# A change to a kernel

A Trainium2 kernel in raw Bass. Each change is traced through the code before it is run; then its result is given, and at the end why.

## The inputs

The reference program's inputs, by name, type and shape:

~~~text
r_strength: float32 [512, 4, 4]
r_x: float32 [512, 256]
L0_rec_er_W1: float32 [256, 256]
L0_rec_er_b1: float32 [256]
L0_rec_er_g1: float32 [256]
L0_rec_er_be1: float32 [256]
L0_rec_er_W2: float32 [2048, 256]
L0_rec_er_b2: float32 [2048]
L0_rec_ei_W1: float32 [256, 256]
L0_rec_ei_b1: float32 [256]
L0_rec_ei_g1: float32 [256]
L0_rec_ei_be1: float32 [256]
L0_rec_ei_W2: float32 [2048, 256]
L0_rec_ei_b2: float32 [2048]
L0_rec_Wq_r: float32 [512, 512]
L0_rec_bq_r: float32 [512]
L0_rec_Wq_i: float32 [512, 512]
L0_rec_bq_i: float32 [512]
L0_rec_Wk_r: float32 [512, 512]
L0_rec_bk_r: float32 [512]
L0_rec_Wk_i: float32 [512, 512]
L0_rec_bk_i: float32 [512]
L0_rec_Wv_r: float32 [512, 512]
L0_rec_bv_r: float32 [512]
L0_rec_Wv_i: float32 [512, 512]
L0_rec_bv_i: float32 [512]
L0_rec_Wo_r: float32 [512, 512]
L0_rec_bo_r: float32 [512]
L0_rec_Wo_i: float32 [512, 512]
L0_rec_bo_i: float32 [512]
L0_rec_int_Wr: float32 [4, 512, 512]
L0_rec_int_Wi: float32 [4, 512, 512]
L0_rec_meas_Mr: float32 [512, 512]
L0_rec_meas_Mi: float32 [512, 512]
L0_rec_post_W: float32 [512, 512]
L0_rec_post_b: float32 [512]
L0_rec_post_g: float32 [512]
L0_rec_post_be: float32 [512]
~~~

## The kernel

This version passes the check below. Parts that the changes do not touch are left out, as marked.

~~~python
from contextlib import ExitStack
import concourse.bass as bass
from concourse import mybir
ALU = mybir.AluOpType
ACT = mybir.ActivationFunctionType
AX = mybir.AxisListType
F32 = mybir.dt.float32
BF16 = mybir.dt.bfloat16
P = 128
B, IN, HID, D, N, OUT, H = 512, 256, 256, 512, 4, 512, 8
HALVES = 2
HB = B // HALVES
BT = B // P
KH = HID // P
KD = D // P
C = H // 2
G = HB // 32
BANKS = 8
SLOTS = 3
SLOT = 2048
DW = 3
AHEAD = 2
TINY = 1e-37
EPS = 1e-5
SCALE = (D // H) ** -0.5
def timeline():
    steps = [("enc",), ("encT",)]
    for h in range(HALVES):
# ... lines 29 to 39 left out
        steps += [("value", h, 0), ("score", h, 3)]
        steps += [("value", h, g) for g in range(1, 4)]
        steps += [("softmax", h)]
        steps += [("value", h, g) for g in range(4, G)]
# ... lines 44 to 54 left out
def tiles_of(step):
# ... lines 56 to 60 left out
    if s == "nodes":
        out = []
        for n in (2 * a[1], 2 * a[1] + 1):
            for dp in range(2):
                out += [(("nodes", a[0], 0, n, dp), "sr_ready", 2), (("nodes", a[0], 1, n, dp), "si_ready", 1)]
        return out
    if s == "qk":
        out = []
        for np_ in range(2):
            for mat, sem, k in (("kr", "qk_by_act", 2), ("ki", "qk_by_dve", 2), ("qr", "qk_by_act", 4), ("qi", "qk_by_dve", 4)):
                out.append((("qk", *a, np_, mat), sem, k))
# ... lines 72 to 74 left out
    if s == "value":
        return [(("value", *a, 0), "vr_ready", 1), (("value", *a, 1), "vi_ready", 1)]
# ... lines 77 to 92 left out
def loads_of(step):
    s, a = step[0], step[1:]
    if s == "nodes":
        return [("W2", 0, a[1]), ("W2", 1, a[1])]
    if s == "qk":
        return [("Wqk", a[1])]
    if s == "value" and a[1] == 0:
        return [("Wv", 0), ("Wv", 1)]
    if s == "attn_out" and a[1] == 0:
        return [("Wo", 0), ("Wo", 1)]
    if s == "inter":
        return [("Wint", a[1], a[2])]
    if s == "meas" and a[0] == 0:
        return [("M", 0), ("M", 1)]
    if s == "post" and a[0] == 0:
        return [("Wp",)]
    return []
def build(nc, out, xT, w1, w2r, w2i, wqk, wvr, wvi, wor, woi, wint, mr, mi, wp, cols, rows, ident, mask, strength):
    steps = timeline()
    number, emptied, counts = {}, {}, {}
    last_tile = {}
    for st in steps:
        for key, sem, k in tiles_of(st):
# ... lines 116 to 119 left out
    loads, load_at = [], {}
    for st in steps:
        for ld in loads_of(st):
# ... lines 123 to 125 left out
    last_use = []
    for st, ld in loads:
        if ld[0] == "Wv":
            last_use.append(("value", st[1], G - 1))
        elif ld[0] == "Wo":
# ... lines 131 to 133 left out
    units, unit_at = [], {}
    for st in steps:
# ... lines 136 to 140 left out
    with ExitStack() as ctx:
        def sb(name, shape, dt=F32):
            return ctx.enter_context(nc.sbuf_tensor(name, shape, dt))
        ps = [ctx.enter_context(nc.psum_tensor(f"bank{i}", [P, 512], F32)) for i in range(BANKS)]
        sems = {}
        def sem(name):
            if name not in sems:
                sems[name] = ctx.enter_context(nc.semaphore(name))
            return sems[name]
        ring = sb("ring", [P, SLOTS, SLOT])
        dw = sb("dw", [P, DW, 1024])
        X = sb("X", [P, 12288])
        Y = sb("Y", [P, 8192])
        T = sb("T", [P, 72 * 256])
        hT = sb("hT", [P, 2, KH, B])
        sq = sb("sq", [P, 2, 512])
        diag = sb("diag", [P, G, 32])
        col = sb("col", [P, cols.shape[1]])
# ... lines 159 to 161 left out
        ones = sb("ones", [P, 2])
# ... lines 163 to 165 left out
        Q = X[:, 0:8192].rearrange("p (u h v q) -> p u h v q", u=2, h=2, v=2)
        K = X[:, 8192:12288].rearrange("p (u h q) -> p u h q", u=2, h=2)
        A = X[:].rearrange("p (r k n b) -> p r k n b", r=3, k=KD, n=N)
        S = Y[:].rearrange("p (e k q) -> p e k q", e=2, k=KD)
        S_node = Y[:].rearrange("p (e k g n b) -> p e k n g b", e=2, k=KD, g=G, n=N)
        MX = Y[:].rearrange("p (r c q) -> p r c q", r=2, c=C)
        def A_rows(r, k, rh):
            return A[:, r, k, :, rh * P:(rh + 1) * P].rearrange("p n (g b) -> p n g b", g=4)
        def t(kb, size):
            return T[:, kb * 256:kb * 256 + size]
        V = t(0, 8192).rearrange("p (g c f) -> p g c f", g=G, c=C)
        PR = t(32, 4096).rearrange("p (u q b) -> p u q b", u=4, q=32)
# ... lines 178 to 190 left out
        U = t(44, 2048).rearrange("p (r n b) -> p r n b", r=2, n=N)
# ... lines 192 to 203 left out
        ssq = t(24, 2048).rearrange("p (r q) -> p r q", r=2)
        ssq1 = t(32, 1024).rearrange("p (k b) -> p k b", k=KD)
# ... lines 206 to 213 left out
        bcol = {}
        at = 0
        for name, k in (("b2r", 16), ("b2i", 16), ("bqr", 4), ("bqi", 4), ("bkr", 4), ("bki", 4), ("bvr", 4),
                        ("bvi", 4), ("bor", 4), ("boi", 4), ("gr", 2), ("ber", 2), ("gi", 2), ("bei", 2)):
            bcol[name] = at
            at += k
        def bias(name, j, lo=0, hi=P):
            return col[lo:hi, bcol[name] + j:bcol[name] + j + 1]
        def slot(st, ld):
            return ring[:, load_at[(st, ld)] % SLOTS, :]
        def unit(*key):
            return dw[:, unit_at[key] % DW, :]
        def bank(key):
            return ps[number[key] % BANKS][:, :]
        def full(eng, key):
            eng.wait_ge(sem("tile_full"), number[key] + 1)
        def read_of(eng, key):
            s, n = emptied[number[key]]
            eng.wait_ge(sem(s), n)
        NV, NA, NP, NR = 18, 3, 7, 3
        sup_index = lambda h, et: h * KD + et
        def superposed(eng, tiles):
            eng.wait_ge(sem("sup_v"), NV * tiles)
            eng.wait_ge(sem("sup_p"), NP * tiles)
            eng.wait_ge(sem("sup_r"), NR * tiles)
        def weighted(eng, dst, k, up):
            o = (0, 3, 5)[k - 1]
            s_ij = st_bc[:, k:k + 5 * (3 - k) + 1:5, :] if up else st_bc[:, 4 * k:4 * k + 5 * (3 - k) + 1:5, :]
            return eng.tensor_tensor(dst[:, k:N] if up else dst[:, 0:N - k], cc[:, o:o + N - k, :], s_ij, ALU.mult)
        def weighted_sum(eng, h, et, r, name, before):
            z = prod[:, r]
            eng.tensor_tensor(z, RI2[h][et][:, r], Wt[:], ALU.mult).then_inc(sem(name), 1)
            eng.wait_ge(sem(name), before + 1)
            eng.tensor_tensor(z[:, 0:2], z[:, 0:2], z[:, 2:4], ALU.add).then_inc(sem(name), 1)
            eng.wait_ge(sem(name), before + 2)
            eng.tensor_tensor(SUP2[h][:, r, et], z[:, 0], z[:, 1], ALU.add).then_inc(sem(name), 1)
        def ssum(eng, h, et):
            ks = slice(0, KD) if et is None else slice(et, et + 1)
            s2 = ssum2[h]
            if h:
                full(eng, ("inter", h, KD - 1, 1, 2))
                superposed(eng, sup_index(h, et) + 1)
            eng.tensor_tensor(s2[:, ks], SUP2[h][:, 0, ks], SUP2[h][:, 1, ks], ALU.add).then_inc(sem("ssum_ready"), 1)
        block = ctx.enter_context(nc.Block())
        @block.sync
        def _(sp):
            sp.dma_start(w1s, w1).then_inc(sem("in_enc"), 16)
            sp.dma_start(b1s, rows[0:1, 0:512].to_broadcast([P, 512])).then_inc(sem("in_b1"), 16)
            sp.dma_start(col[:], cols).then_inc(sem("in_const"), 16)
            sp.dma_start(idn[:], ident).then_inc(sem("in_const"), 16)
            sp.dma_start(msk[:], mask).then_inc(sem("in_const"), 16)
            src = {"W2": lambda e, np_: (w2r, w2i)[e][:, np_, :], "Wqk": lambda c: wqk[:, c, :],
                   "Wv": lambda r: (wvr, wvi)[r], "Wo": lambda r: (wor, woi)[r],
                   "Wint": lambda et, np_: wint[:, et, np_, :], "M": lambda r: (mr, mi)[r], "Wp": lambda: wp}
            for n, (st, ld) in enumerate(loads):
                if n >= SLOTS:
                    sp.wait_ge(sem("tile_full"), last_tile[last_use[n - SLOTS]] + 1)
                    if last_use[n - SLOTS][0] == "inter":
                        sp.wait_ge(sem("dw_ready"), max(v for k, v in unit_at.items() if k[0] == last_use[n - SLOTS]) + 1)
                sp.dma_start(ring[:, n % SLOTS, :], src[ld[0]](*ld[1:])).then_inc(sem(f"slot{n % SLOTS}"), 16)
        @block.tensor
        def _(pe):
            seen = set()
            def begin(key):
                n = number[key]
                if n >= BANKS:
                    s, k = emptied[n - BANKS]
                    pe.wait_ge(sem(s), k)
            def norm(h):
                key = ("norm", h)
                begin(key)
                pe.wait_ge(sem("supsq_ready"), h + 1)
                for bt in range(2):
                    for k in range(KD):
                        mm = pe.matmul(bank(key)[:, 2 * bt:2 * bt + 2], ssq1[:, k, bt * P:(bt + 1) * P], ones[:, 0:2],
                                       start=k == 0, stop=k == KD - 1)
                mm.then_inc(sem("tile_full"), 1)
            def measure(h, op, q, ks, w):
                if q == 2 and h == 0:
                    pe.wait_ge(sem("dw_ready"), unit_at[(("meas", 0), op)] + 1)
                for k in ks:
                    for o in range(2):
                        if q < 2:
                            lhs, rhs = w[q][:, k, (2 * op + o) * P:(2 * op + o + 1) * P], SUP2[h][:, q, k, :]
                        else:
                            lhs = unit(("meas", 0), op).rearrange("p (k o) -> p k o", k=KD)[:, k, o * P:(o + 1) * P]
                            rhs = ssum2[h][:, k, :]
                        mm = pe.matmul(bank(("meas", h, op, q))[:, o * HB:(o + 1) * HB], lhs, rhs,
                                       start=k == 0 and o == 0, stop=k == KD - 1 and o == 1)
                if KD - 1 in ks:
                    mm.then_inc(sem("tile_full"), 1)
            def weights(st, ld):
                n = load_at[(st, ld)]
                if n not in seen:
                    seen.add(n)
                    pe.wait_ge(sem(f"slot{n % SLOTS}"), 16 * (n // SLOTS + 1))
                return slot(st, ld)
            for st in steps:
# ... lines 312 to 321 left out
                        mm.then_inc(sem("tile_full"), 1)
# ... lines 323 to 330 left out
                        mm.then_inc(sem("tile_full"), 1)
                if s == "nodes":
                    h, np_ = a
                    pe.wait_ge(sem("h_ready"), 4 * (2 * h + 2))
                    for n in (0, 1):
                        for dp in range(2):
                            for e in range(2):
# ... lines 338 to 340 left out
                                for d in range(2):
                                    for k in range(KH):
                                        d0 = (2 * dp + d) * P
                                        mm = pe.matmul(bank(key)[:, d * HB:(d + 1) * HB], w[:, k, n, d0:d0 + P],
                                                       hT[:, e, k, h * HB:(h + 1) * HB], start=k == 0, stop=k == KH - 1)
                                mm.then_inc(sem("tile_full"), 1)
                if s == "qk":
                    h, c = a
                    w = weights(st, ("Wqk", c)).rearrange("p (m k d) -> p m k d", m=4, k=KD)
                    if c == 0:
                        read_of(pe, ("nodes", h, 0, 3, 1))
                        read_of(pe, ("nodes", h, 1, 3, 1))
                    for np_ in range(2):
                        for mat, e in ((2, 0), (3, 1), (0, 0), (1, 1)):
                            key = ("qk", h, c, np_, ("qr", "qi", "kr", "ki")[mat])
                            begin(key)
                            for k in range(KD):
                                mm = pe.matmul(bank(key), w[:, mat, k, :], S[:, e, k, np_ * 512:(np_ + 1) * 512],
                                               start=k == 0, stop=k == KD - 1)
                            mm.then_inc(sem("tile_full"), 1)
                if s == "score":
# ... lines 362 to 364 left out
                    for g in range(G):
                        key = ("score", h, c, g)
                        begin(key)
                        for x in range(2):
                            mm = pe.matmul(bank(key)[:, x * 256:(x + 1) * 256], K[:, c % 2, x, g * P:(g + 1) * P],
                                           Q[:, c % 2, x, :, g * P:(g + 1) * P], start=True, stop=True)
                        mm.then_inc(sem("tile_full"), 1)
                if s == "value":
                    h, g = a
                    for e in range(2):
                        key = ("value", h, g, e)
                        begin(key)
                        w = weights(("value", h, 0), ("Wv", e)).rearrange("p (k f) -> p k f", k=KD)
                        for k in range(KD):
                            mm = pe.matmul(bank(key), S[:, e, k, g * P:(g + 1) * P], w[:, k, :],
                                           start=k == 0, stop=k == KD - 1)
                        mm.then_inc(sem("tile_full"), 1)
                if s == "mix":
                    h, gp = a
                    read_of(pe, ("value", h, 2 * gp + 1, 0))
                    read_of(pe, ("value", h, 2 * gp + 1, 1))
                    pe.wait_ge(sem("prob_by_pool"), h * G // 2 + gp + 1)
                    pe.wait_ge(sem("prob_by_dve"), h * G // 2 + gp + 1)
                    for c in range(C):
                        key = ("mix", h, gp, c)
# ... lines 390 to 396 left out
                        mm.then_inc(sem("tile_full"), 1)
# ... lines 398 to 410 left out
                            mm.then_inc(sem("tile_full"), 1)
# ... lines 412 to 429 left out
                        mm.then_inc(sem("tile_full"), 1)
# ... lines 431 to 451 left out
                if s == "post":
# ... lines 453 to 455 left out
                    for bt in range(2):
                        key = ("post", h, bt)
                        begin(key)
                        for k in range(KD):
                            mm = pe.matmul(bank(key), amp2[h].rearrange("p (k b) -> p k b", k=KD)[:, k, bt * P:(bt + 1) * P], w[:, k, :], start=k == 0, stop=k == KD - 1)
                        mm.then_inc(sem("tile_full"), 1)
        @block.scalar
        def _(act):
            act.dma_start(xs[:], xT).then_inc(sem("in_x"), 16)
            act.wait_ge(sem("in_const"), 48)
            for st in steps:
                s, a = st[0], st[1:]
                if s == "enc":
# ... lines 469 to 479 left out
                if s == "nodes":
# ... lines 481 to 483 left out
                    for n in (2 * np_, 2 * np_ + 1):
                        for dp in range(2):
                            key = ("nodes", h, 0, n, dp)
                            full(act, key)
                            for d in range(2):
                                act.activation(S_node[:, 0, 2 * dp + d, n], bank(key)[:, d * HB:(d + 1) * HB].rearrange("p (g b) -> p g b", g=G), ACT.Identity,
                                               bias=bias("b2r", 4 * n + 2 * dp + d)).then_inc(sem("sr_ready"), 1)
                if s == "qk":
# ... lines 492 to 494 left out
                    for np_ in range(2):
# ... lines 496 to 499 left out
                        u = c % 2
                        act.activation(K[0:64, u, 0, nn], src[0:64], ACT.Identity, bias=bias("bkr", c, 0, 64)).then_inc(sem("qk_by_act"), 1)
                        act.activation(K[64:128, u, 1, nn], src[64:128], ACT.Identity, bias=bias("bkr", c, 64, 128)).then_inc(sem("qk_by_act"), 1)
                        key = ("qk", h, c, np_, "qr")
                        full(act, key)
                        src = bank(key)
                        act.activation(Q[0:64, u, 0, 0, nn], src[0:64], ACT.Identity, bias=bias("bqr", c, 0, 64)).then_inc(sem("qk_by_act"), 1)
                        act.activation(Q[64:128, u, 0, 1, nn], src[0:64], ACT.Identity, bias=ncol[0:64, c:c + 1], scale=-1.0).then_inc(sem("qk_by_act"), 1)
                        act.activation(Q[64:128, u, 1, 0, nn], src[64:128], ACT.Identity, bias=bias("bqr", c, 64, 128)).then_inc(sem("qk_by_act"), 1)
                        act.activation(Q[0:64, u, 1, 1, nn], src[64:128], ACT.Identity, bias=ncol[64:128, c:c + 1], scale=-1.0).then_inc(sem("qk_by_act"), 1)
                if s == "score":
                    h, c = a
                    if h and c == 0:
                        act.wait_ge(sem("r_ready"), 2 * KD * h)
                    for g in range(G):
                        i = (h * C + c) * G + g
                        full(act, ("score", h, c, g))
                        if i >= 2:
                            act.wait_ge(sem("diag_ready"), i - 1)
                        act.activation(sq[:, i % 2, :], bank(("score", h, c, g)), ACT.Square).then_inc(sem("sq_ready"), 1)
                if s == "value":
                    h, g = a
                    if g == 0 and h:
                        superposed(act, KD * h)
                        act.wait_ge(sem("supsq_ready"), h)
                        read_of(act, ("norm", h - 1))
                    key = ("value", h, g, 0)
                    full(act, key)
                    dst = V[:, g].rearrange("p c (u f) -> p c u f", u=4)[:, :, 0:4:3, :]
                    act.activation(dst, bank(key).rearrange("p (c u f) -> p c u f", c=C, u=2), ACT.Copy).then_inc(sem("vr_ready"), 1)
                if s == "softmax":
                    (h,) = a
# ... lines 532 to 566 left out
                        act.activation(dst, bank(("inter", h, et, np_, q)).rearrange("p (n b) -> p n b", n=2), ACT.Copy).then_inc(sem("rr_ready"), 1)
                if s == "cosines":
                    h, et = a
                    q = sup_index(h, et)
                    RI = RI2[h][et]
# ... lines 572 to 623 left out
        def _(dve):
            done = {}
            def mark(ins, name):
                done[name] = done.get(name, 0) + 1
                ins.then_inc(sem(name), 1)
                return done[name]
            def step(ins, name):
                dve.wait_ge(sem(name), mark(ins, name))
            def refine(y, x, y_, name, tmp):
                step(dve.tensor_tensor(tmp, y_, y_, ALU.mult), name)
                step(dve.scalar_tensor_tensor(tmp, tmp, -0.5, x, ALU.mult, ALU.mult), name)
                return dve.scalar_tensor_tensor(y, tmp, 1.5, y_, ALU.add, ALU.mult)
            def rnorms(h):
                full(dve, ("norm", h))
                dve.tensor_copy(small[:, 34:36], bank(("norm", h))[:, 0:4:2]).then_inc(sem("norm_read"), 1)
                dve.wait_ge(sem("norm_read"), h + 1)
                step(dve.tensor_scalar(small[:, 10:12], small[:, 34:36], 1e-8, None, ALU.add), "norm_v")
                dve.wait_ge(sem("norm_a"), 2 * h + 2)
                step(refine(rnorm[:, 2 * h:2 * h + 2], small[:, 10:12], small[:, 12:14], "norm_v", small[:, 34:36]), "norm_v")
            def complex_parts(dst, u, key, name, before):
                halves = lambda z: z.rearrange("p (n b) -> p n b", n=2)
                rr = halves(sq[:, u, :])
                full(dve, (*key, 1))
                dve.tensor_tensor(dst[:, 0], rr, halves(bank((*key, 1))), ALU.subtract).then_inc(sem(name), 1)
                dve.tensor_tensor(dst[:, 1], rr, halves(bank((*key, 1))), ALU.add).then_inc(sem(name), 1)
                full(dve, (*key, 2))
                dve.wait_ge(sem(name), before + 2)
                dve.tensor_tensor(dst[:, 1], halves(bank((*key, 2))), dst[:, 1], ALU.subtract).then_inc(sem(name), 1)
# ... lines 652 to 655 left out
            for st in steps:
# ... lines 657 to 678 left out
                if s == "nodes":
                    h, np_ = a
                    if h and np_ == 0:
                        superposed(dve, sup_index(h - 1, KD - 2) + 1)
                    for n in (2 * np_, 2 * np_ + 1):
                        for dp in range(2):
                            key = ("nodes", h, 1, n, dp)
                            full(dve, key)
                            j = bcol["b2i"] + 4 * n + 2 * dp
                            dve.tensor_tensor(S_node[:, 1, 2 * dp:2 * dp + 2, n], bank(key).rearrange("p (d g b) -> p d g b", d=2, g=G),
                                              col[:, j:j + 2].unsqueeze(2).unsqueeze(3).to_broadcast([P, 2, G, 32]), ALU.add).then_inc(sem("si_ready"), 1)
                if s == "qk":
                    h, c = a
                    u = c % 2
                    for np_ in range(2):
# ... lines 694 to 696 left out
                        src = bank(key)
                        dve.tensor_scalar(K[0:64, u, 1, nn], src[0:64], bias("bki", c, 0, 64), None, ALU.add).then_inc(sem("qk_by_dve"), 1)
                        dve.tensor_scalar(K[64:128, u, 0, nn], src[64:128], bias("bki", c, 64, 128), None, ALU.add).then_inc(sem("qk_by_dve"), 1)
                        key = ("qk", h, c, np_, "qi")
                        full(dve, key)
                        src = bank(key)
                        lo, hi = (src[0:64], bias("bqi", c, 0, 64)), (src[64:128], bias("bqi", c, 64, 128))
                        for dst, (x, bb) in ((Q[0:64, u, 1, 0, nn], lo), (Q[64:128, u, 1, 1, nn], lo),
                                             (Q[64:128, u, 0, 0, nn], hi), (Q[0:64, u, 0, 1, nn], hi)):
                            dve.tensor_scalar(dst, x, bb, None, ALU.add).then_inc(sem("qk_by_dve"), 1)
                if s == "score":
                    h, c = a
# ... lines 709 to 715 left out
                if s == "value":
                    h, g = a
                    if g == 0 and h:
                        superposed(dve, KD * h)
                        read_of(dve, ("norm", h - 1))
                    key = ("value", h, g, 1)
                    full(dve, key)
                    dst = V[:, g].rearrange("p c (u f) -> p c u f", u=4)[:, :, 1:3, :]
                    src = bank(key).rearrange("p (c u f) -> p c u f", c=C, u=2)
                    dve.tensor_copy(dst, src).then_inc(sem("vi_ready"), 1)
                if s == "softmax":
                    (h,) = a
# ... lines 728 to 759 left out
                    def spread(g):
                        wk = sm[6].rearrange("p (g q) -> p g q", g=G)
                        if g >= 4:
                            full(dve, ("mix", h, g // 2 - 2, C - 1))
                        dve.tensor_tensor(PR[:, g % 4], wk[:, g].unsqueeze(2).to_broadcast([P, 32, 32]),
                                          msk[:].unsqueeze(1).to_broadcast([P, 32, 32]), ALU.mult).then_inc(sem("prob_by_dve"), 1)
# ... lines 766 to 784 left out
                if s == "inter":
# ... lines 786 to 790 left out
                    R, I = (RI2[h][et][:, r, 2 * np_:2 * np_ + 2, :] for r in range(2))
# ... lines 792 to 794 left out
                    dve.tensor_tensor(I, bank(("inter", h, et, np_, 2)).rearrange("p (n b) -> p n b", n=2), I, ALU.subtract).then_inc(sem("i_ready"), 1)
                if s == "cosines":
                    h, et = a
                    q = sup_index(h, et)
                    RI = RI2[h][et]
# ... lines 800 to 824 left out
                if s == "super":
                    h, et = a
                    q = sup_index(h, et)
                    RI = RI2[h][et]
# ... lines 829 to 846 left out
                if s == "square":
# ... lines 848 to 852 left out
                    dve.tensor_tensor(ssq1[:].rearrange("p k b -> p (k b)"), ssq[:, 0], ssq[:, 1], ALU.add).then_inc(sem("supsq_ready"), 1)
# ... lines 854 to 890 left out
        def _(pool):
            pool.wait_ge(sem("in_const"), 48)
            derived = [0]
            def derive(n):
                st, j, _ = units[n]
                if n >= DW:
                    pool.wait_ge(sem("tile_full"), units[n - DW][2] + 1)
                part = []
                for ld in loads_of(st):
                    k = load_at[(st, ld)]
                    pool.wait_ge(sem(f"slot{k % SLOTS}"), 16 * (k // SLOTS + 1))
                    w = ring[:, k % SLOTS, :]
                    if st[0] == "inter":
                        w = w.rearrange("p (n r f) -> p n r f", n=2, r=2)
                        part = [w[:, :, 0], w[:, :, 1]]
                    else:
                        part.append(w.rearrange("p (k o) -> p k o", k=KD)[:, :, j * 256:(j + 1) * 256])
                d = dw[:, n % DW, :].rearrange("p (a f) -> p a f", a=part[0].shape[1])
                pool.tensor_tensor(d, part[0], part[1], ALU.add).then_inc(sem("dw_ready"), 1)
            def derive_upto(n):
                while derived[0] <= n:
                    derive(derived[0])
                    derived[0] += 1
            for at_, st in enumerate(steps):
                s, a = st[0], st[1:]
                if s == "score":
# ... lines 917 to 927 left out
                    def spread(g):
                        wk = sm[6].rearrange("p (g q) -> p g q", g=G)
                        if g >= 4:
                            full(pool, ("mix", h, g // 2 - 2, C - 1))
                        pool.wait_ge(sem("smx_out"), 16 * (h + 1))
                        pool.tensor_tensor(PR[:, g % 4], wk[:, g].unsqueeze(2).to_broadcast([P, 32, 32]),
                                           msk[:].unsqueeze(1).to_broadcast([P, 32, 32]), ALU.mult).then_inc(sem("prob_by_pool"), 1)
# ... lines 935 to 952 left out
                if s == "inter":
# ... lines 954 to 958 left out
                    R = RI2[h][et][:, 0, 2 * np_:2 * np_ + 2, :]
# ... lines 960 to 983 left out
                    pool.wait_ge(sem("supsq_ready"), HALVES)
# ... lines 985 to 988 left out
def kernel(r_strength, r_x, **w):
# ... lines 990 to 993 left out
    def tiles(m):
        k, n = m.shape
        return m.reshape(k // P, P, n).transpose(1, 0, 2)
    def turned(v):
        return v.reshape(*v.shape[:-1], -1, 2, 64)[..., ::-1, :].reshape(v.shape)
    def columns(v):
        return v.reshape(-1, P).T
    def w2(m):
        m = m.T.reshape(KH, P, 2, 2, D)
        return m.transpose(1, 2, 0, 3, 4).reshape(P, 2, -1)
    qk = np.stack([tiles(m) for m in (g["Wq_r"].T, turned(g["Wq_i"].T), g["Wk_r"].T, turned(g["Wk_i"].T))], 1)
    qk = qk.reshape(P, 4, KD, C, P).transpose(0, 3, 1, 2, 4).reshape(P, C, -1)
    vi = g["Wv_i"].T
    inter = np.stack([g["int_Wr"], g["int_Wi"]], 1)
    inter = inter.reshape(2, 2, 2, KD, P, KD, P)
    inter = inter.transpose(6, 3, 0, 1, 2, 5, 4).reshape(P, KD, 2, -1)
# ... lines 1010 to 1015 left out
    arrays = {
# ... lines 1017 to 1024 left out
        "mask": np.tile(np.eye(32, dtype=np.float32), (4, 1)),
# ... lines 1026 to 1029 left out
    for name, arr in arrays.items():
        sent[f"in_{name}"] = np.ascontiguousarray(arr)
        args[name] = nc.dram_tensor(f"in_{name}", arr.shape, mybir.dt.from_np(arr.dtype), kind="ExternalInput").ap()
    out = nc.dram_tensor("out", (B, OUT), F32, kind="ExternalOutput").ap()
# ... lines 1034 to 1037 left out
~~~

## The check

Each version is built for the chip and then run in the instruction-level simulator with its race detector on. The run must end, and the outputs must be finite and agree with the reference within bounds. A version can fail by a data race, a semaphore race, a deadlock, NaN or inf, wrong values, a read of memory that it has not written, or a refusal by the build. The simulator fills memory that was never written with NaN and refuses most reads of bytes that still belong to an earlier tile. The race detector takes semaphore waits and drains, with what follows from them, as order. Queue order serves between TensorE's matmuls and transposes, except in the row-tile case below; on another engine it does not order a compute instruction's write after an earlier compute instruction's read, whatever the distance. It also counts as data races, when nothing orders them, two engines on one PSUM bank and 32-partition quadrant, reads included; two matmuls from different row tiles of one tiling mode into one bank and quadrant; and two Pool instructions in which different Q7 cores both read or both write the same 16 partitions, the cores being counted from each operand's start partition. A wait on an engine's compute instruction covers its earlier compute instructions. Most reads of SBUF or PSUM bytes last written under another tensor's name are refused, padding included.

## Change 1, to the kernel above

~~~diff
--- before.py
+++ after.py
@@ -5,6 +5,7 @@
 ACT = mybir.ActivationFunctionType
 AX = mybir.AxisListType
 F32 = mybir.dt.float32
+F32R = mybir.dt.float32r
 BF16 = mybir.dt.bfloat16
 P = 128
 B, IN, HID, D, N, OUT, H = 512, 256, 256, 512, 4, 512, 8
@@ -18,6 +19,8 @@
 BANKS = 8
 SLOTS = 3
 SLOT = 2048
+SOFTMAX_AT = 2
+SPLITS = 4
 DW = 3
 AHEAD = 2
 TINY = 1e-37
@@ -37,10 +40,11 @@
             steps += [("square", h - 1), ("norm", h - 1), ("rnorm", h - 1)]
         steps += [("qk", h, 1)]
         steps += [("score", h, 0), ("qk", h, 2), ("score", h, 1), ("qk", h, 3), ("score", h, 2)]
-        steps += [("value", h, 0), ("score", h, 3)]
-        steps += [("value", h, g) for g in range(1, 4)]
+        steps += [("value", h, 0, 0), ("score", h, 3)]
+        steps += [("value", h, 0, g) for g in range(1, G)]
+        steps += [("value", h, 1, g) for g in range(SOFTMAX_AT)]
         steps += [("softmax", h)]
-        steps += [("value", h, g) for g in range(4, G)]
+        steps += [("value", h, 1, g) for g in range(SOFTMAX_AT, G)]
         steps += [("mix", h, gp) for gp in range(G // 2)]
         steps += [("attn_out", h, 0), ("attn_out", h, 1)]
         for et in range(KD):
@@ -62,18 +66,18 @@
         out = []
         for n in (2 * a[1], 2 * a[1] + 1):
             for dp in range(2):
-                out += [(("nodes", a[0], 0, n, dp), "sr_ready", 2), (("nodes", a[0], 1, n, dp), "si_ready", 1)]
+                out += [(("nodes", a[0], e, n, dp), "s_lo_ready", 2) for e in range(2)]
         return out
     if s == "qk":
         out = []
-        for np_ in range(2):
-            for mat, sem, k in (("kr", "qk_by_act", 2), ("ki", "qk_by_dve", 2), ("qr", "qk_by_act", 4), ("qi", "qk_by_dve", 4)):
-                out.append((("qk", *a, np_, mat), sem, k))
+        for m, k in (("k", 2), ("q", 4)):
+            for np_ in range(2):
+                out += [(("qk", *a, np_, m + "r"), "qk_by_act", k), (("qk", *a, np_, m + "i"), "qk_by_dve", k)]
         return out
     if s == "score":
         return [(("score", *a, g), "sq_ready", 1) for g in range(G)]
     if s == "value":
-        return [(("value", *a, 0), "vr_ready", 1), (("value", *a, 1), "vi_ready", 1)]
+        return [(("value", *a), "vi_ready" if a[1] else "vr_ready", 1)]
     if s == "mix":
         return [(("mix", *a, c), "mix_by_dve" if c % 2 else "mix_by_act", 4) for c in range(C)]
     if s == "attn_out":
@@ -96,8 +100,8 @@
         return [("W2", 0, a[1]), ("W2", 1, a[1])]
     if s == "qk":
         return [("Wqk", a[1])]
-    if s == "value" and a[1] == 0:
-        return [("Wv", 0), ("Wv", 1)]
+    if s == "value" and a[2] == 0:
+        return [("Wv", a[1])]
     if s == "attn_out" and a[1] == 0:
         return [("Wo", 0), ("Wo", 1)]
     if s == "inter":
@@ -125,12 +129,22 @@
             loads.append([st, ld])
     last_use = []
     for st, ld in loads:
-        if ld[0] == "Wv":
-            last_use.append(("value", st[1], G - 1))
-        elif ld[0] == "Wo":
+        if ld[0] == "Wo":
             last_use.append(("attn_out", st[1], 1))
         else:
             last_use.append(st)
+    splits, split_at = [], {}
+    for st, ld in loads:
+        if st[0] in ("qk", "value"):
+            for j in range(2):
+                split_at[(st, j)] = len(splits)
+                if st[0] == "qk":
+                    last = number[("qk", st[1], st[2], 1, "qi" if j else "ki")]
+                else:
+                    last = number[("value", st[1], st[2], G - 1)]
+                splits.append((st, ld, j, last))
+    splits_half = len(splits) // HALVES
+    assert splits_half % SPLITS == 0
     units, unit_at = [], {}
     for st in steps:
         if st[0] == "inter" or st == ("meas", 0):
@@ -148,10 +162,13 @@
                 sems[name] = ctx.enter_context(nc.semaphore(name))
             return sems[name]
         ring = sb("ring", [P, SLOTS, SLOT])
-        dw = sb("dw", [P, DW, 1024])
-        X = sb("X", [P, 12288])
-        Y = sb("Y", [P, 8192])
-        T = sb("T", [P, 72 * 256])
+        regions = (("X", [P, 12288]),
+                   ("Y", [P, 8192]),
+                   ("T", [P, 72 * 256]),
+                   ("dw", [P, DW, 1024]))
+        with ExitStack() as first:
+            X, Y, T, dw = (first.enter_context(nc.sbuf_tensor(n, shape, F32)) for n, shape in regions)
+        Xs, Ys, Ts, dws = (sb(n + "_split", shape, F32R) for n, shape in regions)
         hT = sb("hT", [P, 2, KH, B])
         sq = sb("sq", [P, 2, 512])
         diag = sb("diag", [P, G, 32])
@@ -163,11 +180,13 @@
         small = sb("small", [P, 40])
         rnorm = sb("rnorm", [P, 2 * HALVES])
         ssum0 = sb("ssum0", [P, KD, HB])
-        Q = X[:, 0:8192].rearrange("p (u h v q) -> p u h v q", u=2, h=2, v=2)
-        K = X[:, 8192:12288].rearrange("p (u h q) -> p u h q", u=2, h=2)
+        Q = T[:, 0:8192].rearrange("p (u h v q) -> p u h v q", u=2, h=2, v=2)
+        K = T[:, 8192:12288].rearrange("p (u h q) -> p u h q", u=2, h=2)
         A = X[:].rearrange("p (r k n b) -> p r k n b", r=3, k=KD, n=N)
-        S = Y[:].rearrange("p (e k q) -> p e k q", e=2, k=KD)
-        S_node = Y[:].rearrange("p (e k g n b) -> p e k n g b", e=2, k=KD, g=G, n=N)
+        S = [z[:, 0:8192].rearrange("p (e k q) -> p e k q", e=2, k=KD) for z in (Ys, Xs)]
+        S_node = [z[:, 0:8192].rearrange("p (e k g n b) -> p e k n g b", e=2, k=KD, g=G, n=N) for z in (Ys, Xs)]
+        split_ring = [z.rearrange("p (s f) -> p s f", s=2) for z in
+                      (Xs[:, 8192:10240], Xs[:, 10240:12288], Ts[:, 56 * 256:64 * 256], dws[:, 1:3, :].rearrange("p a f -> p (a f)"))]
         MX = Y[:].rearrange("p (r c q) -> p r c q", r=2, c=C)
         def A_rows(r, k, rh):
             return A[:, r, k, :, rh * P:(rh + 1) * P].rearrange("p n (g b) -> p n g b", g=4)
@@ -201,8 +220,8 @@
         stat = t(26, 48).rearrange("p (u e s) -> p u e s", u=BT, e=2)
         aggr = t(27, 16).rearrange("p (u e s) -> p u e s", u=BT, e=2)
         ev = [t(28 + j, 8).rearrange("p (u e) -> p u e", u=BT) for j in range(4)]
-        ssq = t(24, 2048).rearrange("p (r q) -> p r q", r=2)
-        ssq1 = t(32, 1024).rearrange("p (k b) -> p k b", k=KD)
+        ssq = t(48, 2048).rearrange("p (r q) -> p r q", r=2)
+        ssq1 = [z.rearrange("p (k b) -> p k b", k=KD) for z in (sq[:].rearrange("p u f -> p (u f)"), t(36, 1024))]
         MRI2 = [X[:, j * 2048:(j + 1) * 2048].rearrange("p (r o b) -> p r o b", r=2, o=KD) for j in (0, 1)]
         msq = X[:, 4096:6144].rearrange("p (r q) -> p r q", r=2)
         m2, my, my2 = (X[:, j * 1024:(j + 1) * 1024] for j in (6, 7, 8))
@@ -222,7 +241,35 @@
         def slot(st, ld):
             return ring[:, load_at[(st, ld)] % SLOTS, :]
         def unit(*key):
-            return dw[:, unit_at[key] % DW, :]
+            return dw[:, place(unit_at[key]), :]
+        def place(n):
+            return turn(n) % DW
+        def turn(n):
+            st = units[n][0]
+            return n - unit_at[(("inter", st[1] if st[0] == "inter" else HALVES - 1, 0, 0), 0)]
+        def split(st, j):
+            return split_ring[split_at[(st, j)] % SPLITS]
+        def split_free(eng, n):
+            h = n // splits_half
+            if n % splits_half >= SPLITS:
+                eng.wait_ge(sem("tile_full"), splits[n - SPLITS][3] + 1)
+            elif h:
+                full(eng, ("inter", h - 1, KD - 1, 1, 2))
+                if n % SPLITS == 2:
+                    superposed(eng, KD * h)
+        def split_source(n):
+            st, ld, j, _ = splits[n]
+            return slot(st, ld)[:, j * 1024:(j + 1) * 1024]
+        def split_before(st):
+            s, a = st[0], st[1:]
+            base = a[0] * splits_half if len(a) else 0
+            if s == "nodes" and a[1] == 1:
+                return base + 2
+            if s == "qk":
+                return base + 2 * (a[1] + 2)
+            if s == "value" and a[1] == 0 and a[2] in (0, 1):
+                return base + splits_half
+            return 0
         def bank(key):
             return ps[number[key] % BANKS][:, :]
         def full(eng, key):
@@ -267,7 +314,10 @@
                    "Wint": lambda et, np_: wint[:, et, np_, :], "M": lambda r: (mr, mi)[r], "Wp": lambda: wp}
             for n, (st, ld) in enumerate(loads):
                 if n >= SLOTS:
-                    sp.wait_ge(sem("tile_full"), last_tile[last_use[n - SLOTS]] + 1)
+                    if last_use[n - SLOTS][0] in ("qk", "value"):
+                        sp.wait_ge(sem("w_lo_ready"), split_at[(last_use[n - SLOTS], 1)] + 1)
+                    else:
+                        sp.wait_ge(sem("tile_full"), last_tile[last_use[n - SLOTS]] + 1)
                     if last_use[n - SLOTS][0] == "inter":
                         sp.wait_ge(sem("dw_ready"), max(v for k, v in unit_at.items() if k[0] == last_use[n - SLOTS]) + 1)
                 sp.dma_start(ring[:, n % SLOTS, :], src[ld[0]](*ld[1:])).then_inc(sem(f"slot{n % SLOTS}"), 16)
@@ -279,13 +329,17 @@
                 if n >= BANKS:
                     s, k = emptied[n - BANKS]
                     pe.wait_ge(sem(s), k)
+            def products(dst, lhs, rhs, start, stop):
+                for n, (x, y) in enumerate(((0, 0), (0, 1), (1, 0))):
+                    mm = pe.matmul(dst, lhs[x], rhs[y], start=start and n == 0, stop=stop and n == 2)
+                return mm
             def norm(h):
                 key = ("norm", h)
                 begin(key)
                 pe.wait_ge(sem("supsq_ready"), h + 1)
                 for bt in range(2):
                     for k in range(KD):
-                        mm = pe.matmul(bank(key)[:, 2 * bt:2 * bt + 2], ssq1[:, k, bt * P:(bt + 1) * P], ones[:, 0:2],
+                        mm = pe.matmul(bank(key)[:, 2 * bt:2 * bt + 2], ssq1[h][:, k, bt * P:(bt + 1) * P], ones[:, 0:2],
                                        start=k == 0, stop=k == KD - 1)
                 mm.then_inc(sem("tile_full"), 1)
             def measure(h, op, q, ks, w):
@@ -346,18 +400,19 @@
                                 mm.then_inc(sem("tile_full"), 1)
                 if s == "qk":
                     h, c = a
-                    w = weights(st, ("Wqk", c)).rearrange("p (m k d) -> p m k d", m=4, k=KD)
                     if c == 0:
-                        read_of(pe, ("nodes", h, 0, 3, 1))
                         read_of(pe, ("nodes", h, 1, 3, 1))
-                    for np_ in range(2):
-                        for mat, e in ((2, 0), (3, 1), (0, 0), (1, 1)):
-                            key = ("qk", h, c, np_, ("qr", "qi", "kr", "ki")[mat])
-                            begin(key)
-                            for k in range(KD):
-                                mm = pe.matmul(bank(key), w[:, mat, k, :], S[:, e, k, np_ * 512:(np_ + 1) * 512],
-                                               start=k == 0, stop=k == KD - 1)
-                            mm.then_inc(sem("tile_full"), 1)
+                    for m in range(2):
+                        pe.wait_ge(sem("w_lo_ready"), split_at[(st, m)] + 1)
+                        w = split(st, m).rearrange("p s (e k d) -> p s e k d", e=2, k=KD)
+                        for np_ in range(2):
+                            for e in range(2):
+                                key = ("qk", h, c, np_, "kq"[m] + "ri"[e])
+                                begin(key)
+                                for k in range(KD):
+                                    mm = products(bank(key), [w[:, x, e, k, :] for x in range(2)],
+                                                  [S[x][:, e, k, np_ * 512:(np_ + 1) * 512] for x in range(2)], k == 0, k == KD - 1)
+                                mm.then_inc(sem("tile_full"), 1)
                 if s == "score":
                     h, c = a
                     read_of(pe, ("qk", h, c, 1, "qr"))
@@ -370,19 +425,21 @@
                                            Q[:, c % 2, x, :, g * P:(g + 1) * P], start=True, stop=True)
                         mm.then_inc(sem("tile_full"), 1)
                 if s == "value":
-                    h, g = a
-                    for e in range(2):
-                        key = ("value", h, g, e)
-                        begin(key)
-                        w = weights(("value", h, 0), ("Wv", e)).rearrange("p (k f) -> p k f", k=KD)
-                        for k in range(KD):
-                            mm = pe.matmul(bank(key), S[:, e, k, g * P:(g + 1) * P], w[:, k, :],
-                                           start=k == 0, stop=k == KD - 1)
-                        mm.then_inc(sem("tile_full"), 1)
+                    h, e, g = a
+                    key = ("value", h, e, g)
+                    begin(key)
+                    for k in range(KD):
+                        first = ("value", h, e, 0)
+                        if g == 0 and k % 2 == 0:
+                            pe.wait_ge(sem("w_lo_ready"), split_at[(first, k // 2)] + 1)
+                        w = split(first, k // 2).rearrange("p s (k f) -> p s k f", k=2)
+                        mm = products(bank(key), [S[x][:, e, k, g * P:(g + 1) * P] for x in range(2)],
+                                      [w[:, x, k % 2, :] for x in range(2)], k == 0, k == KD - 1)
+                    mm.then_inc(sem("tile_full"), 1)
                 if s == "mix":
                     h, gp = a
-                    read_of(pe, ("value", h, 2 * gp + 1, 0))
-                    read_of(pe, ("value", h, 2 * gp + 1, 1))
+                    read_of(pe, ("value", h, 0, 2 * gp + 1))
+                    read_of(pe, ("value", h, 1, 2 * gp + 1))
                     pe.wait_ge(sem("prob_by_pool"), h * G // 2 + gp + 1)
                     pe.wait_ge(sem("prob_by_dve"), h * G // 2 + gp + 1)
                     for c in range(C):
@@ -463,8 +520,16 @@
         def _(act):
             act.dma_start(xs[:], xT).then_inc(sem("in_x"), 16)
             act.wait_ge(sem("in_const"), 48)
+            split_done = 0
             for st in steps:
                 s, a = st[0], st[1:]
+                while split_done < split_before(st):
+                    n = split_done
+                    k = load_at[splits[n][:2]]
+                    split_free(act, n)
+                    act.wait_ge(sem(f"slot{k % SLOTS}"), 16 * (k // SLOTS + 1))
+                    act.activation(split_ring[n % SPLITS][:, 0], split_source(n), ACT.Copy).then_inc(sem("w_hi_ready"), 1)
+                    split_done += 1
                 if s == "enc":
                     act.wait_ge(sem("var_ready"), 1)
                     act.activation(ev[1][:], ev[0][:], ACT.Abs_reciprocal_sqrt).then_inc(sem("rstd0_ready"), 1)
@@ -483,23 +548,28 @@
                         superposed(act, sup_index(h - 1, KD - 2) + 1)
                     for n in (2 * np_, 2 * np_ + 1):
                         for dp in range(2):
-                            key = ("nodes", h, 0, n, dp)
-                            full(act, key)
-                            for d in range(2):
-                                act.activation(S_node[:, 0, 2 * dp + d, n], bank(key)[:, d * HB:(d + 1) * HB].rearrange("p (g b) -> p g b", g=G), ACT.Identity,
-                                               bias=bias("b2r", 4 * n + 2 * dp + d)).then_inc(sem("sr_ready"), 1)
+                            for e in range(2):
+                                key = ("nodes", h, e, n, dp)
+                                full(act, key)
+                                for d in range(2):
+                                    act.activation(S_node[0][:, e, 2 * dp + d, n], bank(key)[:, d * HB:(d + 1) * HB].rearrange("p (g b) -> p g b", g=G), ACT.Identity,
+                                                   bias=bias("b2i" if e else "b2r", 4 * n + 2 * dp + d)).then_inc(sem("s_hi_ready"), 1)
                 if s == "qk":
                     h, c = a
                     if h == 0 and c == 0:
                         act.wait_ge(sem("ncol_ready"), 1)
+                    if h and c == 0:
+                        superposed(act, KD * h)
+                    u = c % 2
                     for np_ in range(2):
                         nn = slice(np_ * 512, (np_ + 1) * 512)
                         key = ("qk", h, c, np_, "kr")
                         full(act, key)
                         src = bank(key)
-                        u = c % 2
                         act.activation(K[0:64, u, 0, nn], src[0:64], ACT.Identity, bias=bias("bkr", c, 0, 64)).then_inc(sem("qk_by_act"), 1)
                         act.activation(K[64:128, u, 1, nn], src[64:128], ACT.Identity, bias=bias("bkr", c, 64, 128)).then_inc(sem("qk_by_act"), 1)
+                    for np_ in range(2):
+                        nn = slice(np_ * 512, (np_ + 1) * 512)
                         key = ("qk", h, c, np_, "qr")
                         full(act, key)
                         src = bank(key)
@@ -511,19 +581,18 @@
                     h, c = a
                     if h and c == 0:
                         act.wait_ge(sem("r_ready"), 2 * KD * h)
+                        read_of(act, ("norm", h - 1))
                     for g in range(G):
                         i = (h * C + c) * G + g
                         full(act, ("score", h, c, g))
                         if i >= 2:
                             act.wait_ge(sem("diag_ready"), i - 1)
                         act.activation(sq[:, i % 2, :], bank(("score", h, c, g)), ACT.Square).then_inc(sem("sq_ready"), 1)
-                if s == "value":
-                    h, g = a
-                    if g == 0 and h:
-                        superposed(act, KD * h)
-                        act.wait_ge(sem("supsq_ready"), h)
-                        read_of(act, ("norm", h - 1))
-                    key = ("value", h, g, 0)
+                if s == "value" and a[1] == 0:
+                    h, e, g = a
+                    key = ("value", h, 0, g)
+                    if g in (0, G // 2):
+                        full(act, ("score", h, 3 if g else 2, G - 1))
                     full(act, key)
                     dst = V[:, g].rearrange("p c (u f) -> p c u f", u=4)[:, :, 0:4:3, :]
                     act.activation(dst, bank(key).rearrange("p (c u f) -> p c u f", c=C, u=2), ACT.Copy).then_inc(sem("vr_ready"), 1)
@@ -679,16 +748,21 @@
                 if s == "nodes":
                     h, np_ = a
                     if h and np_ == 0:
-                        superposed(dve, sup_index(h - 1, KD - 2) + 1)
+                        full(dve, ("inter", h - 1, KD - 1, 1, 2))
                     for n in (2 * np_, 2 * np_ + 1):
                         for dp in range(2):
-                            key = ("nodes", h, 1, n, dp)
-                            full(dve, key)
-                            j = bcol["b2i"] + 4 * n + 2 * dp
-                            dve.tensor_tensor(S_node[:, 1, 2 * dp:2 * dp + 2, n], bank(key).rearrange("p (d g b) -> p d g b", d=2, g=G),
-                                              col[:, j:j + 2].unsqueeze(2).unsqueeze(3).to_broadcast([P, 2, G, 32]), ALU.add).then_inc(sem("si_ready"), 1)
+                            for e in range(2):
+                                key = ("nodes", h, e, n, dp)
+                                done["s_lo"] = done.get("s_lo", 0) + 2
+                                dve.wait_ge(sem("s_hi_ready"), done["s_lo"])
+                                for d in range(2):
+                                    dve.scalar_tensor_tensor(S_node[1][:, e, 2 * dp + d, n], bank(key)[:, d * HB:(d + 1) * HB].rearrange("p (g b) -> p g b", g=G),
+                                                             bias("b2i" if e else "b2r", 4 * n + 2 * dp + d), S_node[0][:, e, 2 * dp + d, n],
+                                                             ALU.add, ALU.subtract).then_inc(sem("s_lo_ready"), 1)
                 if s == "qk":
                     h, c = a
+                    if h and c == 0:
+                        superposed(dve, KD * h)
                     u = c % 2
                     for np_ in range(2):
                         nn = slice(np_ * 512, (np_ + 1) * 512)
@@ -697,6 +771,8 @@
                         src = bank(key)
                         dve.tensor_scalar(K[0:64, u, 1, nn], src[0:64], bias("bki", c, 0, 64), None, ALU.add).then_inc(sem("qk_by_dve"), 1)
                         dve.tensor_scalar(K[64:128, u, 0, nn], src[64:128], bias("bki", c, 64, 128), None, ALU.add).then_inc(sem("qk_by_dve"), 1)
+                    for np_ in range(2):
+                        nn = slice(np_ * 512, (np_ + 1) * 512)
                         key = ("qk", h, c, np_, "qi")
                         full(dve, key)
                         src = bank(key)
@@ -713,12 +789,9 @@
                             dve.wait_ge(sem("smx_in"), 16 * h)
                         dve.tensor_reduce(diag[:, g, c * 8:(c + 1) * 8], sq[:, i % 2, :].rearrange("p (x v n b) -> p x v n b", x=2, v=2, n=N)[:, :, 0],
                                           AX.X, ALU.add).then_inc(sem("diag_ready"), 1)
-                if s == "value":
-                    h, g = a
-                    if g == 0 and h:
-                        superposed(dve, KD * h)
-                        read_of(dve, ("norm", h - 1))
-                    key = ("value", h, g, 1)
+                if s == "value" and a[1] == 1:
+                    h, e, g = a
+                    key = ("value", h, 1, g)
                     full(dve, key)
                     dst = V[:, g].rearrange("p c (u f) -> p c u f", u=4)[:, :, 1:3, :]
                     src = bank(key).rearrange("p (c u f) -> p c u f", c=C, u=2)
@@ -850,7 +923,7 @@
                         superposed(dve, KD)
                         ssum(dve, h, None)
                     dve.wait_ge(sem("norm_a"), 2 * h + 1)
-                    dve.tensor_tensor(ssq1[:].rearrange("p k b -> p (k b)"), ssq[:, 0], ssq[:, 1], ALU.add).then_inc(sem("supsq_ready"), 1)
+                    dve.tensor_tensor(ssq1[h][:].rearrange("p k b -> p (k b)"), ssq[:, 0], ssq[:, 1], ALU.add).then_inc(sem("supsq_ready"), 1)
                 if s == "rnorm":
                     rnorms(*a)
                 if s == "meas":
@@ -893,8 +966,10 @@
             derived = [0]
             def derive(n):
                 st, j, _ = units[n]
-                if n >= DW:
+                if turn(n) >= DW:
                     pool.wait_ge(sem("tile_full"), units[n - DW][2] + 1)
+                else:
+                    pool.wait_ge(sem("tile_full"), splits[splits_half * (st[1] + 1) - 1][3] + 1)
                 part = []
                 for ld in loads_of(st):
                     k = load_at[(st, ld)]
@@ -905,14 +980,20 @@
                         part = [w[:, :, 0], w[:, :, 1]]
                     else:
                         part.append(w.rearrange("p (k o) -> p k o", k=KD)[:, :, j * 256:(j + 1) * 256])
-                d = dw[:, n % DW, :].rearrange("p (a f) -> p a f", a=part[0].shape[1])
+                d = dw[:, place(n), :].rearrange("p (a f) -> p a f", a=part[0].shape[1])
                 pool.tensor_tensor(d, part[0], part[1], ALU.add).then_inc(sem("dw_ready"), 1)
             def derive_upto(n):
                 while derived[0] <= n:
                     derive(derived[0])
                     derived[0] += 1
-            for at_, st in enumerate(steps):
+            split_done = 0
+            for st in steps:
                 s, a = st[0], st[1:]
+                while split_done < split_before(st):
+                    n = split_done
+                    pool.wait_ge(sem("w_hi_ready"), n + 1)
+                    pool.tensor_tensor(split_ring[n % SPLITS][:, 1], split_source(n), split_ring[n % SPLITS][:, 0], ALU.subtract).then_inc(sem("w_lo_ready"), 1)
+                    split_done += 1
                 if s == "score":
                     h, c = a
                     for g in range(G):
@@ -1001,7 +1082,7 @@
     def w2(m):
         m = m.T.reshape(KH, P, 2, 2, D)
         return m.transpose(1, 2, 0, 3, 4).reshape(P, 2, -1)
-    qk = np.stack([tiles(m) for m in (g["Wq_r"].T, turned(g["Wq_i"].T), g["Wk_r"].T, turned(g["Wk_i"].T))], 1)
+    qk = np.stack([tiles(m) for m in (g["Wk_r"].T, turned(g["Wk_i"].T), g["Wq_r"].T, turned(g["Wq_i"].T))], 1)
     qk = qk.reshape(P, 4, KD, C, P).transpose(0, 3, 1, 2, 4).reshape(P, C, -1)
     vi = g["Wv_i"].T
     inter = np.stack([g["int_Wr"], g["int_Wi"]], 1)
~~~

### Trace

1. The hunks in order:
- Constants: F32R, SOFTMAX_AT=2, SPLITS=4.
- timeline: value steps become (h, e, g). All of e=0 comes first, with softmax after two e=1 steps.
- tiles_of: nodes tiles are released by s_lo_ready (2 each), qk order becomes k then q, and value has one tile per step.
- loads_of, last_use: Wv is loaded per e. A `splits` list with two halves per Wqk or Wv load is added.
- Memory: X, Y, T, dw are allocated, released and allocated again as F32R `_split` tensors. Q and K move to T, S becomes a hi/lo pair in Ys and Xs, and split_ring has four places.
- ssq and ssq1 move.
- Helpers: place, turn, split_free, split_before.
- sync: ring reuse for qk and value waits on w_lo_ready.
- PE: three-product matmuls.
- ACT: writes hi splits, hi nodes and Q/K halves, with new waits.
- DVE: writes lo nodes and e=1 values.
- Pool: writes lo splits, and derive has new waits.
- Host: Wqk is packed Kr, Ki, Qr, Qi.

2. Space and names. The four regions keep their shapes and order, and F32R has the same 4 bytes, so the total does not grow and the second allocation lands on the first. Is anything read under the wrong name? PE reads S and split_ring only through Ys, Xs, Ts, dws; ACT writes the hi part and DVE or Pool the lo part under those names. A, MX and dw units are written through X, Y, dw by evacuations and derive before their readers. T[14336:16384] is written as Ts; which plain T views sit there is left out.

3. Tile numbers. qk in tiles_of: kr0, ki0, kr1, ki1, qr0, qi0, qr1, qi1. PE loops m, np_, e with `"kq"[m] + "ri"[e]`, the same order. ACT increments give 2, 4, 8, 12, as do DVE's. Nodes go n, dp, e on both sides. Value tiles follow the steps. The counts agree.

4. Nodes evacuation. ACT writes `S_node[0]` twice and raises s_hi_ready by 2. DVE waits `done["s_lo"]` = 2, 4, ..., 16 for half 0, then reads the same bank. Could ACT and DVE meet in a bank? DVE starts only after both ACT reads, and ACT's next tile is another bank. PE reuses the bank on s_lo_ready. In `scalar_tensor_tensor` only in0 is in PSUM, so the operands are legal: (psum + bias) - hi.

5. Split counts. Per half there are 4 qk × 2 + 2 value × 2 = 12 splits, divisible by 4. split_before asks for 2 at nodes(h,1), then 4, 6, 8, 10 at qk 0..3 and 12 at value(h,0,0). Split 4 (qk 2, half 0) waits `splits[0][3]`, the ki tile np_=1 of qk 0; ACT asks for it before qk 1, after evacuating qk 0. Split 10 (Wv 1) waits the last k tile of qk 3, already produced. Split 11 waits its last q tile.

6. Can loads stall this? Half 0 loads: W2 ×4 (0-3), Wqk 4-7, Wv 8-9. Load 4 waits nodes(0,0), which ACT and DVE have served. Load 6 waits W2 number 3, used by nodes(0,1). Load 8 waits w_lo_ready for qk 1's second half, value 4; load 9 needs 6. Each need precedes its wait in step order. Reuse of a ring slot on w_lo_ready also covers ACT's reader, because Pool waited w_hi_ready first.

7. Split overwrites. ACT rewrites place n%4 only after PE's last use. Pool's earlier read of hi is before w_lo_ready, which PE awaited, so that chain orders it too. Split 12 waits the last half-0 inter tile, which frees A's third part (X 8192:12288). Split 14 (T 56..64 KiB) adds `superposed(eng, KD * h)`. Split 15 covers dw places 1 and 2; half-0 units are consumed by then.

8. dw in the other direction: `turn(n) < DW` makes Pool wait for the last value tile of that half, split 11 or 23. Turns 0, 1, 2 use places 0, 1, 2; turn 3 waits unit n-3 at the same place, and meas turns continue half 1's count. Would Pool derive half-1 units too early and block its own split work? The derive_upto calls are left out. The earlier version already had to keep half-1 Wint waits out of half 0, since those loads sit behind half 1's Wqk and Wv in the ring; nothing printed shows otherwise.

9. V over Q. V[:, g] takes T[1024g:1024g+1024], so g 0..3 lies on Q u=0 (c=0, 2) and g 4..7 on u=1 (c=1, 3). ACT at g=0 does `full(act, ("score", h, 3 if g else 2, G - 1))`, which is score 2; at g=4 it is score 3. The e=1 tiles follow score 3 on PE, and matmuls complete in program order by the Trainium skill's TensorE page, so DVE's full() suffices. K lies under PR, written only after softmax, which needs all of score 3.

10. Q/K in half 1 land on T that cosines and super used. Both ACT and DVE have `superposed(..., KD * h)` at c == 0. In half 0, ACT and DVE write after full(qk), whose PE chain waited on s_lo_ready, covering earlier DVE work, and w_lo_ready, covering Pool's. Whether super(h-1, 3) precedes qk(h, 0) in the timeline is left out; if it came later, ACT's wait could hold up Pool.

11. Removed waits. The value steps lose superposed, supsq_ready and read_of(norm). These protected what lay under V, with ssq at 24..32 KiB; ssq is now at 48..56, and ssq1 has left 32..36. ssq1[0] is sq, whose next writer is ACT in score(1, 0), where `read_of(act, ("norm", h - 1))` was added. rnorm comes earlier in the steps, so this does not deadlock. DVE's write to sq waits norm_a, after super and so after the inter reads of sq. DVE's nodes wait becomes full(inter), which frees A in X[0:8192], plus s_hi_ready.

12. Arithmetic. products gives hi·hi + hi·lo + lo·hi, start only at k=0, n=0 and stop at the end; outputs are 512 fp32, one bank. The host packs K first, matching source columns 0:1024 for j=0. Value half j holds k = 2j, 2j+1, and PE indexes k//2 and k%2. Dropping lo·lo is small.

13. `at_` vanishes from Pool's loop; no printed line uses it, and the left-out ones cannot be judged. Weighing all: the riskiest new access is V written over Q, closed by the two score waits; next is dws places shared with dw units, closed by derive's wait on the last split tile. The printed lines leave no open fault, so the forecast is a pass, with residual risk in hidden T views and step order.

Verdict before the run: it passes the check (chance of passing: 73 in 100).

### Result

The version passed the check.

## Why change 1 passed

A near version failed with a data race:

~~~text
PsumBankConflict: PSUM bank conflict (core 0): DVE READ(bank0) and the earlier Activation READ(bank0) both use PSUM bank 0, partitions 0-31, and nothing orders them: the earlier instruction is Activation instruction #20 and engine DVE is only synchronized with Activation instructions through #19.
Prior Instruction I-2879 : ACT Activation out=[dt.float32r@Y_split_set+1024:[[8192, 128], [128, 8], [1, 32]]] in=[dt.float32@bank0_set+256:[[512, 128], [1, 256]], dt.float32@col_set+1:[[72, 128], [1, 1]], 1, 0] func=ActivationFunctionType.Identity  update:S[s_hi_ready]++1
[cut]
~~~

From that version to this one:

~~~diff
--- before.py
+++ after.py
@@ -244,6 +244,8 @@
             return dw[:, place(unit_at[key]), :]
         def place(n):
-            first = unit_at[(("inter", units[n][0][1] if units[n][0][0] == "inter" else HALVES - 1, 0, 0), 0)]
-            return (n - first) % DW
+            return turn(n) % DW
+        def turn(n):
+            st = units[n][0]
+            return n - unit_at[(("inter", st[1] if st[0] == "inter" else HALVES - 1, 0, 0), 0)]
         def split(st, j):
             return split_ring[split_at[(st, j)] % SPLITS]
@@ -752,7 +754,7 @@
                             for e in range(2):
                                 key = ("nodes", h, e, n, dp)
+                                done["s_lo"] = done.get("s_lo", 0) + 2
+                                dve.wait_ge(sem("s_hi_ready"), done["s_lo"])
                                 for d in range(2):
-                                    done["s_lo_ready"] = done.get("s_lo_ready", 0) + 1
-                                    dve.wait_ge(sem("s_hi_ready"), done["s_lo_ready"])
                                     dve.scalar_tensor_tensor(S_node[1][:, e, 2 * dp + d, n], bank(key)[:, d * HB:(d + 1) * HB].rearrange("p (g b) -> p g b", g=G),
                                                              bias("b2i" if e else "b2r", 4 * n + 2 * dp + d), S_node[0][:, e, 2 * dp + d, n],
@@ -965,5 +967,5 @@
             def derive(n):
                 st, j, _ = units[n]
-                if place(n) == n % DW and n >= DW or n - DW >= 2 * KD:
+                if turn(n) >= DW:
                     pool.wait_ge(sem("tile_full"), units[n - DW][2] + 1)
                 else:
@@ -979,5 +981,5 @@
                     else:
                         part.append(w.rearrange("p (k o) -> p k o", k=KD)[:, :, j * 256:(j + 1) * 256])
-                d = dw[:, n % DW, :].rearrange("p (a f) -> p a f", a=part[0].shape[1])
+                d = dw[:, place(n), :].rearrange("p (a f) -> p a f", a=part[0].shape[1])
                 pool.tensor_tensor(d, part[0], part[1], ALU.add).then_inc(sem("dw_ready"), 1)
             def derive_upto(n):
~~~

In `nodes`, ACT and DVE now both read the same PSUM tile: ACT writes the high part with two `act.activation` calls (d = 0, 1), and DVE reads the same bank to form the low part. This is where the near version broke.

The near version waited once per d, with the count rising by 1. DVE's d = 0 read therefore waited only for ACT's first half, while ACT's second half could still be reading that bank. The message shows this: Activation #20 reads `bank0_set+256` and writes `Y_split_set+1024`, so it is d = 1, and DVE is ordered only through #19, which is likely the d = 0 call.

The rule is in the check's text and the skill's PSUM page: two engines on one bank and quadrant conflict, reads and disjoint columns included.

The passing version moves the wait before the d loop: `done["s_lo"] = done.get("s_lo", 0) + 2`, then `dve.wait_ge(sem("s_hi_ready"), done["s_lo"])`. Both ACT reads have then finished. ACT's next tile is another bank, and PE refills a bank only on `s_lo_ready`, which DVE raises twice per tile.

The edits to `place`, `turn` and `derive` do not bear on this message; no printed run isolates them.

On a chip. No chip run of this version is shown, and a pass in the simulator leaves that open.

The trace in hindsight. Step 4 decided it: it asked whether ACT and DVE could meet in a bank and closed that on the two-increment wait. One count in it is false: "2, 4, ..., 16 for half 0". A `nodes` step has 2 × 2 × 2 = 8 tiles and a half has two such steps, so 16 tiles and counts 2 to 32.

Steps 2, 8, 10, 11 and 13 rested partly on left-out lines: other T views, the `derive_upto` calls, the place of super(h-1, 3), the ACT lines behind `norm_a`, and uses of `at_`. The pass settles these for the simulator: no race, stall or build error followed from them. Step 9's account of V over Q also stands.

To carry over. When a second engine starts to read a PSUM tile that another engine evacuates in several instructions, check that its wait covers all of those instructions on the bank, not only the half that it needs.
